# A change to a kernel

A Trainium2 kernel in raw Bass. Each change is traced through the code before it is run; then its result is given, and at the end why.

## The inputs

From the reference program:

~~~python
kernel_name = 'mk_xattn_ffn_d1_seqx_r8_8a0d96'
~~~

The reference program's inputs, by name, type and shape:

~~~text
x: float32 [16, 64, 256]
ctx_2048: float32 [16, 64, 256]
L0_xattn_gamma: float32 []
L0_ffn_w_gate: float32 [1024, 256]
L0_ffn_w_up: float32 [1024, 256]
L0_ffn_w_down: float32 [256, 1024]
L0_ffn_ln_weight: float32 [1024]
~~~

## The kernel

This version passes the check below. Parts that the changes do not touch are left out, as marked.

~~~python
from contextlib import ExitStack
import concourse.bass as bass
from concourse import mybir
ALU = mybir.AluOpType
ACT = mybir.ActivationFunctionType
AX = mybir.AxisListType
F32 = mybir.dt.float32
BF16 = mybir.dt.bfloat16
F16 = mybir.dt.float16
P = 128
B, D, L = 16, 64, 256
HEADS = 8
DH = D // HEADS
ROWS = B * D
T = ROWS // P
BH = P // DH
HALF = BH // 2
HID = 1024
PARTS = 3
REP = DH * PARTS
STACK = REP * PARTS
STACK_M = STACK + PARTS
A_BANKS = 3
MBUF = 4
QT, LT, KC = L // P, L // P, L // P
IC = HID // P
NBUF = 3
LAG = 14
RING = 8
GROUP = 4
SCALE = float(DH) ** -0.5
EPS = 1e-5
RMS_EPS = 1e-6
QP = 127.0
HALF_LOW = 1536.0
ROUND = 12582912.0 + 0x6600
N_W = float(HID * L)
DMA = 16
PE_CTX, PE_M, PE_OTR, PE_RET, PE_ATR = 13, 21, 66, 70, 82
PE_G0, PE_G1, PE_HTR0, PE_HTR1, PE_DOWN = 86, 88, 105, 111, 113
ACT_CTX0, ACT_CTX, ACT_M, ACT_O, ACT_AQ, ACT_AT = -31, 15, 20, 62, 80, 81
ACT_T0, ACT_T1, ACT_SQ, ACT_HQ, ACT_H0, ACT_H1 = 84, 88, 92, 101, 110, 114
DVE_DEN, DVE_NORM, DVE_X1, DVE_LN, DVE_AGGR, DVE_XN, DVE_AMAX = 65, 66, 67, 69, 70, 74, 74
DVE_GU0, DVE_H0, DVE_GU1, DVE_H1, DVE_HMAX, DVE_OUT = 87, 88, 90, 90, 95, 113
POOL_M, DVE_M, DVE_MAX, POOL_RSTD = 22, 23, (0,), 79
POOL_A, POOL_HW0, POOL_HW1, POOL_CR, POOL_H = 85, 97, 98, 99, 104
SP_OUT = 119
QK_AT = (-22, 38, 58, 75, 92, 108, 124)
LOAD_AT = (19, 53, 71, 101, 133, 165, 197)
DVE_STAT, POOL_XHAT, ACT_QK1, POOL_QK1, ACT_QK2, POOL_QK3, QK_STORE = -12, -3, -6, 4, 8, 16, 12
ACT_W, ACT_LNW, SP_X3 = (27, 35), 40, 37
ACT_WS, PE_W, DVE_W = (-8, 40, 56), (30, 51, 57), (30, 54, 56)
POOL_WQ, DVE_WQ = (35, 55, 68), (38, 55, 68)
WB_AT, WB_LAG, WB_BANK, WB_DVE = (43, 54, 59, 63, 73, 79), 0, (1, 1, 0, 1, 1, 0), (0, 1, 0, 1, 0, 1)
BANK_CTX, BANK_M, BANK_OTR, BANK_RET, BANK_ATR, BANK_HTR0, BANK_HTR1, BANK_DOWN = 1, 1, 0, 0, 1, 0, 1, 0
FIRST = -BH
HEAD_WORK, A_WORK, A_FILL, MT_FILL = 14, 5, 3, 3
A_LATE, A_DENSE = 38, 24
A_PAIRS = (15, 18, 20, 23, 26, 28, 30, 33)
PE_M0, ACT_M0, DVE_M0 = 28, 16, 25
PV_LAG = 2
PERIOD = 2 * BH
LAST = (PERIOD * (T - 1) + SP_OUT) // 2 + 2
N = BH * T
def tile_at(m, r):
    u, rest = divmod(m - r, PERIOD)
    return u if rest == 0 and 0 <= u < T else None
def split_at(m, r):
    return QK_AT.index(m - r) + 1 if m - r in QK_AT else None
def half_at(m, r):
    k, rest = divmod(m - r, PERIOD // 2)
    return k if rest == 0 and 0 <= k < 2 * T else None
def unit(n):
    t, i = divmod(n, BH)
    return t, i, HALF * (i // HALF) + 2 * (i % GROUP) + (i % HALF) // GROUP
def a_slot(n):
    return A_PAIRS[n // 2] + n % 2 if n < BH else A_LATE + n - BH if n < A_DENSE else 2 * n
A_AT = {a_slot(n): n for n in range(N)}
assert list(A_AT) == sorted(A_AT) and len(A_AT) == N
def a_unit(n):
    return unit(n)[2] if n >= BH else HALF * (n // HALF) + n % HALF // 2 + GROUP * (n % 2)
def before(n, home):
    return 1 + max([-1] + [k for k in range(n) if home(k) is home(n)])
def b_unit(s):
    return s if s >= BH else s // GROUP * GROUP + (0, 2, 1, 3)[s % GROUP]
def build(nc, x, ctx_in, gamma, w_gate, w_up, w_down, ln_weight, out):
    q_scratch = nc.dram_tensor("q_scratch", (T, DH, PARTS, BH, L), BF16, kind="Internal").ap()
    k_scratch = nc.dram_tensor("k_scratch", (T, PARTS, DH, BH, L), BF16, kind="Internal").ap()
    x_rows = x.rearrange("(g b) d l -> g (b d) l", g=T)
    ctx_rows = ctx_in.rearrange("(g b) d l -> g (b d) l", g=T)
    out_rows = out.rearrange("(g b) d l -> g (b d) l", g=T)
    with ExitStack() as ctx:
        def sb(name, shape, dt=F32):
            return ctx.enter_context(nc.sbuf_tensor(name, shape, dt))
        def ps(name):
            return ctx.enter_context(nc.psum_tensor(name, [P, 512], F32))
        def sem(name):
            return ctx.enter_context(nc.semaphore(name))
# ... lines 99 to 114 left out
        rest = sb("rest", [P, 2, 2, L])
        q_parts = sb("q_parts", [P, T, PARTS, L], BF16)
        k_parts = sb("k_parts", [P, T, PARTS, L], BF16)
        q_stack = sb("q_stack", [STACK_M, NBUF, BH, L], BF16)
        k_stack = sb("k_stack", [STACK_M, NBUF, BH, L], BF16)
        one_rows = sb("one_rows", [PARTS, L], BF16)
        mneg = sb("mneg", [P, MBUF, HALF * QT])
        mrest = sb("mrest", [P, 2, HALF * QT])
        m_parts = sb("m_parts", [P, 2, PARTS, HALF * QT], BF16)
        mt = sb("mt", [STACK, 2, P], BF16)
        pick = sb("pick", [STACK, HALF * QT], BF16)
# ... lines 126 to 149 left out
        k_strips = th[:, :, :].rearrange("p c (j l) -> p (c j) l", l=L)
        gu = sb("gu", [P, 2, 512])
        h = sb("h", [P, HID])
        unused = sb("unused", [P, HID * L // P])
        hw = sb("hw", [P, HID])
        hq = sb("hq", [P, HID])
        hT = sb("hT", [P, IC, P], BF16)
        ssq = sb("ssq", [P, 2])
        hvar = sb("hvar", [P, 1])
        hrms = sb("hrms", [P, 1])
# ... lines 160 to 193 left out
        s_p3 = sem("third_part")
        s_parts = [sem(f"parts_stored{t}") for t in range(1, T)]
        s_ones = sem("ones_loaded")
        s_stack = [sem(f"stack_loaded{i}") for i in range(NBUF)]
# ... lines 198 to 228 left out
        s_gu = sem("gate_used")
        s_h = sem("h_done")
        s_ssq = sem("sum_of_squares")
        s_hw = sem("h_weighted")
# ... lines 233 to 249 left out
        s_wtr = sem("w_transposed")
        s_wT = sem("wT_act")
        s_wTd = sem("wT_dve")
        s_dve = sem("dve_chain")
        s_pool = sem("pool_chain")
        block = ctx.enter_context(nc.Block())
        def low(rows):
            return rows.bitcast(F16)[:, 0::2]
        def half_bank(bank):
            return bank[:, :].bitcast(F16)
        def gate_up(u, c):
            return (psA[0], psA[1]) if (u, c) == (T - 1, 1) else (psG, psU)
        def w_rows(k):
            w, r = divmod(k, 2)
            src = half_bank(banks[WB_BANK[k]])
            if w < 2:
                return wgT[:, w, :, 512 * r:512 * (r + 1)], src.rearrange("p (a b) -> p a b", a=KC)
            return wdT[:, 4 * r:4 * r + 4, :].rearrange("p a b -> p (a b)"), src
        WB = {m: k for k, m in enumerate(WB_AT)}
        def store(eng, t, k, c):
            src, dst = ((k_parts, k_scratch[t, c]), (q_parts, q_scratch[t, :, c]))[k]
            eng.dma_start(dst.rearrange("d b l -> b d l"), src[:, t, c, :]).then_inc(s_parts[t - 1], DMA)
        def first_rest(eng, t, k):
            eng.wait_ge(s_p1, 2 * t + k - 1)
            eng.tensor_tensor(rest[:, t % 2, k, :], (c_sb[:, t, :], xhat[:, t % 4, :])[k],
                              (k_parts, q_parts)[k][:, t, 0, :], ALU.subtract).then_inc(s_r1, 1)
        def split_max(eng, k, link):
            eng.wait_ge(s_red, HALF * (k + 1))
            if k >= 2:
                eng.wait_ge(s_mt, k - 1)
            worst, part = mneg[:, k % MBUF, :], m_parts[:, k % 2]
            link(eng.tensor_copy(part[:, 0, :], worst))
            link(eng.tensor_tensor(mrest[:, k % 2, :], worst, part[:, 0, :], ALU.subtract))
            link(eng.tensor_copy(part[:, 1, :], mrest[:, k % 2, :]))
            eng.tensor_tensor(part[:, 2, :], mrest[:, k % 2, :], part[:, 1, :], ALU.subtract).then_inc(s_ms, 1)
        def third_part(eng, t, k):
            eng.wait_ge(s_p2, 2 * t + k - 1)
            part = (k_parts, q_parts)[k]
            eng.tensor_tensor(part[:, t, 2, :], rest[:, t % 2, k, :], part[:, t, 1, :], ALU.subtract).then_inc(s_p3, 1)
        def weigh(eng, u, c):
            eng.wait_ge(s_h, 2 * u + c + 1)
            if u:
                eng.wait_ge(s_hq, u)
            else:
                eng.wait_ge(s_lnw, 2 * DMA)
            half = slice(c * 512, (c + 1) * 512)
            eng.tensor_tensor(hw[:, half], h[:, half], lnw[:, half], ALU.mult).then_inc(s_hw, 1)
        def load_k(eng, t, a, units):
            rows = k_scratch[t, :, :, units].rearrange("c d b l -> (c d) (b l)")
            eng.dma_start(k_stack[a:STACK:PARTS, t % NBUF, units].rearrange("p b l -> p (b l)"),
                          rows).then_inc(s_stack[t % NBUF], DMA)
        def load_q(eng, t, c, units):
            rows = q_scratch[t, :, :, units].rearrange("d a b l -> (d a) (b l)")
            eng.dma_start(q_stack[REP * c:REP * (c + 1), t % NBUF, units].rearrange("p b l -> p (b l)"),
                          rows).then_inc(s_stack[t % NBUF], DMA)
        def x_group(t):
            return t if t < 2 else 2 + t // 4
        def load_x(eng, g):
            eng.dma_start(c_sb[:, g, :], ctx_rows[g].rearrange("g p l -> p g l")).then_inc(s_c[x_group(g.start)], DMA)
            eng.dma_start(x_sb[:, g, :], x_rows[g].rearrange("g p l -> p g l")).then_inc(s_x[x_group(g.start)], DMA)
        def load_w(eng, k):
            w = (w_gate, w_up, w_down)[k]
            eng.dma_start(w_sb[:, k, :].rearrange("p (c n) -> p c n", c=w.shape[0] // P),
                          w.rearrange("(c p) n -> p c n", p=P)).then_inc(s_w[k], DMA)
        def max_at(m, r, first):
            return 0 if m == first else half_at(m, r) or None
        def load_ones(eng):
            eng.wait_ge(s_rows, 1)
            eng.dma_start(k_stack[STACK:STACK_M].rearrange("p g b l -> p (g b) l"),
                          one_rows[:, :].unsqueeze(1).to_broadcast([PARTS, NBUF * BH, L])).then_inc(s_ones, DMA)
        @block.sync
        def _(sp):
            for t in range(2):
                sp.dma_start(c_sb[:, t, :], ctx_rows[t]).then_inc(s_c[t], DMA)
                sp.dma_start(x_sb[:, t, :], x_rows[t]).then_inc(s_x[t], DMA)
            load_x(sp, slice(2, 4))
            load_w(sp, 0)
            for m in range(2 * FIRST, 2 * LAST):
                if m == SP_X3:
                    load_x(sp, slice(4, T))
                t = split_at(m, QK_STORE)
                if t is not None:
                    for c in range(PARTS):
                        for k in range(1 if t == 1 else 0, 2):
                            sp.wait_ge((s_p1, s_p2, s_p3)[c], 2 * t + k - 1)
                            store(sp, t, k, c)
                if m in LOAD_AT:
                    t = LOAD_AT.index(m) + 1
                    units = slice(0, BH)
                    if t >= NBUF:
                        sp.wait_ge(s_b, BH * (t - NBUF + 1))
                    sp.wait_ge(s_parts[t - 1], 2 * PARTS * DMA)
                    for c in range(PARTS):
                        load_k(sp, t, c, units)
                    for c in range(PARTS):
                        load_q(sp, t, c, units)
                k = half_at(m, ACT_M)
                if k and k >= 2:
                    t, half = divmod(k, 2)
                    sp.wait_ge(s_mtsb, k + 1)
                    sp.dma_start(q_stack[STACK:STACK_M, t % NBUF, half * HALF:(half + 1) * HALF, :]
                                 .rearrange("c b (q l) -> c (b q) l", q=QT), mt[0:PARTS * HALF * QT, k % 2, :]).then_inc(s_mrow[half], DMA)
                u = tile_at(m, SP_OUT)
                if u is not None:
                    sp.wait_ge(s_out, u + 1)
                    sp.dma_start(out_rows[u], y_sb[:, u % 2, :]).then_inc(s_st[u % 2], DMA)
            for i in range(2):
                sp.wait_ge(s_st[i], DMA * (T // 2))
        @block.tensor
        def _(pe):
            read = {}
            def take(bank, reader, count):
                if bank in read:
                    pe.wait_ge(*read[bank])
                elif banks[bank] is psG:
                    pe.wait_ge(s_exp, BH)
                read[bank] = (reader, count)
            def keep_clock(count):
                for _ in range(count):
                    pe.matmul(psB[0][:, :], aT[:, 0, :], wgT[:, 0, 0, 0:512], start=True, stop=True)
            a_banks = psA + [psO]
            b_banks = psB + [psG]
            def a_home(n):
                return a_banks[n % (A_BANKS + 1)] if n < BH else psA[n % A_BANKS]
            def b_home(s):
                return b_banks[s % 3] if s < BH else psB[s % 2]
            def a_free(n):
                if before(n, a_home):
                    pe.wait_ge(s_red, before(n, a_home))
            def b_free(s):
                if before(s, b_home):
                    pe.wait_ge(s_exp, before(s, b_home))
            def idle_work(count):
                for _ in range(count):
                    pe.matmul(psB[0][:, 0:KC * P], aT[:, 0, :], aT[:, :, :].rearrange("p a b -> p (a b)"), start=True, stop=True)
            def strips(bh):
                rows = slice(32 * (bh // GROUP), 32 * (bh // GROUP) + 32)
                return xhat[rows, 0, :], k_strips[rows, bh % GROUP, :]
            pe.wait_ge(s_aT0, 1)
            idle_work(HEAD_WORK)
            pe.wait_ge(s_ident, 3)
            for m in range(2 * FIRST, 2 * LAST):
                n, after = divmod(m, 2)
                k = A_AT.get(m)
                if k is not None and k < BH and k % 2 == 0:
# ... lines 395 to 401 left out
                    for qt in range(QT):
                        for j in range(2):
# ... lines 404 to 406 left out
                            if qt == QT - 1:
                                mm.then_inc(s_a, 1)
                    if m < PE_M0:
                        idle_work(A_FILL)
                if k is not None and k >= BH:
                    t, i, bh = unit(k)
                    if i == 0:
                        pe.wait_ge(s_stack[t % NBUF], 2 * PARTS * DMA * ((t + NBUF - 1) // NBUF))
                    a_free(k)
                    for qt in range(QT):
# ... lines 417 to 438 left out
                if after and BH <= b < N:
                    t, i, bh = unit(b)
                    if b == BH:
                        pe.wait_ge(s_ones, DMA)
                    if i % HALF == 0:
                        pe.wait_ge(s_mrow[i // HALF], DMA * t)
                    b_free(b)
                    for lt in range(LT):
# ... lines 447 to 469 left out
                if t is not None:
                    take(BANK_CTX, s_vt, 2 * (t + 1))
                    pe.wait_ge(s_c[x_group(t)], DMA)
                    for lt in range(LT):
                        mm = pe.transpose(banks[BANK_CTX][:, lt * P:(lt + 1) * P], c_sb[:, t, lt * P:(lt + 1) * P], ident[:, :])
                    mm.then_inc(s_ctr, 1)
                k = max_at(m, PE_M, PE_M0)
                if k is not None:
                    take(BANK_M, s_mtsb, k + 1)
                    pe.wait_ge(s_ms, k + 1)
                    pe.transpose(banks[BANK_M][0:PARTS * HALF * QT, 0:P // 2].bitcast(BF16),
                                 m_parts[:, k % 2].rearrange("p c n -> p (c n)"), ident_b[:, :]).then_inc(s_mt, 1)
                    if k == 0:
                        idle_work(MT_FILL)
                if m in PE_W:
                    w = PE_W.index(m)
                    take(1, s_wm, w + 1)
                    pe.wait_ge(s_ws, w + 1)
                    pe.matmul(psU[:, 0:1], ones[:, :], wsum[:, w:w + 1], start=True, stop=True).then_inc(s_wt, 1)
                if m in WB:
                    k = WB[m]
                    bank = half_bank(banks[WB_BANK[k]])
                    take(WB_BANK[k], (s_wT, s_wTd)[WB_DVE[k]], WB_DVE[:k + 1].count(WB_DVE[k]))
                    w, r = divmod(k, 2)
                    pe.wait_ge(s_wq, w + 1)
# ... lines 495 to 497 left out
                            at = (4 * r + row) * L + kc * P
                        else:
                            ic, hc = 4 * r + j // 2, j % 2
                            at = hc * HID + ic * P
                        mm = pe.transpose(bank[:, j * P:(j + 1) * P], low(w_sb[:, w, at:at + P]), ident_h[:, :])
                    mm.then_inc(s_wtr, 1)
                u = tile_at(m, PE_OTR)
                if u is not None:
                    take(BANK_OTR, s_on, 2 * (u + 1))
                    pe.wait_ge(s_oev, u + 1)
                    for k in range(4):
                        mm = pe.transpose(banks[BANK_OTR][:, k * P:(k + 1) * P], o_sb[:, k * P:(k + 1) * P], ident[:, :])
                    mm.then_inc(s_otr, 1)
                u = tile_at(m, PE_RET)
                if u is not None:
                    take(BANK_RET, s_x1, u + 1)
                    pe.wait_ge(s_on, 2 * (u + 1))
                    for qt in range(QT):
                        mm = pe.transpose(banks[BANK_RET][:, qt * P:(qt + 1) * P],
                                          on[:, qt].rearrange("p a b d -> p (a b d)"), ident[:, :])
                    mm.then_inc(s_ret, 1)
                u = tile_at(m, PE_ATR)
                if u is not None:
                    take(BANK_ATR, s_aT, u + 1)
                    pe.wait_ge(s_aq, u + 1)
                    for kc in range(KC):
                        mm = pe.transpose(half_bank(banks[BANK_ATR])[:, kc * P:(kc + 1) * P], low(aq[:, kc * P:(kc + 1) * P]), ident_h[:, :])
                    mm.then_inc(s_atr, 1)
                for c, r in ((0, PE_G0), (1, PE_G1)):
                    u = tile_at(m, r)
                    if u is not None:
                        if c == 0:
                            pe.wait_ge(s_aT, u + 1)
                            pe.wait_ge(s_wT, WB_DVE.count(0))
                            pe.wait_ge(s_wTd, WB_DVE.count(1))
                        if (u, c) == (T - 1, 1):
                            pe.wait_ge(s_red, N)
                        for w, bank, done, reader in ((0, gate_up(u, c)[0], s_g, s_gu), (1, gate_up(u, c)[1], s_u, s_h)):
                            if (u, c) != (T - 1, 1):
                                take(w, reader, 2 * u + c + 1)
                            for kc in range(KC):
                                mm = pe.matmul(bank[:, :], aT[:, kc, :], wgT[:, w, kc, c * 512:(c + 1) * 512],
                                               start=(kc == 0), stop=(kc == KC - 1))
                            mm.then_inc(done, 1)
                        if (u, c) == (T - 1, 1):
                            keep_clock(4)
                            pe.wait_ge(s_h, 2 * T - 1)
                            keep_clock(4)
                            pe.wait_ge(s_h, 2 * T)
                            keep_clock(6)
                            pe.wait_ge(s_hmax, T)
                            keep_clock(2)
                u = tile_at(m, PE_HTR0)
                if u is not None and u < T - 1:
                    pe.wait_ge(s_hq, u + 1)
                    take(BANK_HTR0, s_hT, u + 1)
                    for ic in range(IC):
                        mm = pe.transpose(half_bank(banks[BANK_HTR0])[:, ic * P:(ic + 1) * P],
                                          low(hq[:, ic * P:(ic + 1) * P]), ident_h[:, :])
                    mm.then_inc(s_htr, 1)
                for c, r in ((0, PE_HTR0), (1, PE_HTR1)):
                    if tile_at(m, r) == T - 1:
                        pe.wait_ge((s_hq_last, s_hq)[c], (1, T)[c])
                        take((BANK_HTR0, BANK_HTR1)[c], (s_hT_last, s_hT)[c], (1, T)[c])
                        for j in range(4):
                            ic = 4 * c + j
                            mm = pe.transpose(half_bank(banks[(BANK_HTR0, BANK_HTR1)[c]])[:, j * P:(j + 1) * P],
                                              low(hq[:, ic * P:(ic + 1) * P]), ident_h[:, :])
                        mm.then_inc(s_htr, 1)
                u = tile_at(m, PE_DOWN)
                if u is not None:
                    take(BANK_DOWN, s_out, u + 1)
                    for ic in range(IC):
                        if ic == 0 and u == T - 1:
                            pe.wait_ge(s_hT_last, 1)
                        elif ic == (0 if u < T - 1 else IC // 2):
                            pe.wait_ge(s_hT, u + 1)
                        mm = pe.matmul(banks[BANK_DOWN][:, 0:L], hT[:, ic, :], wdT[:, ic, :], start=(ic == 0), stop=(ic == IC - 1))
                    mm.then_inc(s_y, 1)
        @block.scalar
        def _(act):
            load_ones(act)
            for m in range(2 * FIRST, 2 * LAST):
                n, after = divmod(m, 2)
                b = n - LAG
                if after and 0 <= b < N:
                    act.wait_ge(s_b, b + 1)
                    if b >= RING:
                        act.wait_ge(s_pv, (b - RING) // GROUP + 1)
                    bank = (psB + [psG])[b % 3] if b < BH else psB[b % 2]
                    act.activation(probs[:, b_unit(b) % RING, :], bank[:, :], ACT.Exp, scale=SCALE).then_inc(s_exp, 1)
                t = split_at(m, ACT_QK1)
                if t is not None:
                    act.wait_ge(s_c[x_group(t)], DMA)
                    act.activation(k_parts[:, t, 0, :], c_sb[:, t, :], ACT.Copy).then_inc(s_p1, 1)
                    act.wait_ge(s_xhat, t)
                    act.activation(q_parts[:, t, 0, :], xhat[:, t % 4, :], ACT.Copy).then_inc(s_p1, 1)
                t = split_at(m, ACT_QK2)
                if t is not None:
                    for k in range(2):
                        act.wait_ge(s_r1, 2 * t + k - 1)
                        act.activation((k_parts, q_parts)[k][:, t, 1, :], rest[:, t % 2, k, :], ACT.Copy).then_inc(s_p2, 1)
                t = split_at(m, QK_STORE)
                if t == 1:
                    for c in range(PARTS):
                        act.wait_ge((s_p1, s_p2, s_p3)[c], 2 * t - 1)
                        store(act, t, 0, c)
                if m in ACT_W:
                    load_w(act, ACT_W.index(m) + 1)
                if m == ACT_LNW:
                    act.dma_start(lnw[:, :], ln_weight.partition_broadcast(P)).then_inc(s_lnw, DMA)
                    act.dma_start(gam[:, :], gamma.partition_broadcast(P)).then_inc(s_lnw, DMA)
                if m in ACT_WS:
                    k = ACT_WS.index(m)
                    act.wait_ge(s_w[k], DMA)
                    act.activation(unused[:, :], w_sb[:, k, :], ACT.Abs,
                                   accum_out=wsum[:, k:k + 1]).then_inc(s_ws, 1)
                    act.wait_ge(s_ws, k + 1)
                k = max_at(m, ACT_M, ACT_M0)
                if k is not None:
                    act.wait_ge(s_mt, k + 1)
                    if k == 0:
                        act.wait_ge(s_pick, 2)
                    elif k == 2 or k == 3:
                        act.wait_ge(s_b, HALF * (k - 1))
                    elif k >= 4:
                        act.wait_ge(s_mrow[k % 2], DMA * (k // 2 - 1))
                    act.activation(mt[0:PARTS * HALF * QT, k % 2, :], banks[BANK_M][0:PARTS * HALF * QT, 0:P // 2].bitcast(BF16),
                                   ACT.Copy).then_inc(s_mtsb, 1)
                u = tile_at(m, ACT_O)
                if u is not None:
                    act.wait_ge(s_pv, (BH // GROUP) * (u + 1))
                    if u:
                        act.wait_ge(s_otr, u)
                    act.activation(o_sb[:, :], psO[:, :], ACT.Copy).then_inc(s_oev, 1)
                if m - WB_LAG in WB and not WB_DVE[WB[m - WB_LAG]]:
                    k = WB[m - WB_LAG]
                    act.wait_ge(s_wtr, k + 1)
                    dst, src = w_rows(k)
                    act.activation(dst, src, ACT.Identity, bias=-HALF_LOW).then_inc(s_wT, 1)
                u = tile_at(m, ACT_AQ)
                if u is not None:
                    act.wait_ge(s_asig, u + 1)
                    if u:
                        act.wait_ge(s_atr, u)
                    act.activation(aq[:, :], xn[:, :], ACT.Identity, bias=ROUND, scale=a_sig[:, 0:1]).then_inc(s_aq, 1)
                u = tile_at(m, ACT_AT)
                if u is not None:
                    act.wait_ge(s_atr, u + 1)
                    if u:
                        act.wait_ge(s_u, 2 * u)
                    act.activation(aT[:, :, :].rearrange("p a b -> p (a b)"), half_bank(banks[BANK_ATR])[:, 0:KC * P], ACT.Identity,
                                   bias=-HALF_LOW).then_inc(s_aT, 1)
                for c, r in ((0, ACT_T0), (1, ACT_T1)):
                    u = tile_at(m, r)
                    if u is not None:
                        act.wait_ge(s_g, 2 * u + c + 1)
                        act.wait_ge(s_tsc, u + 1)
                        if u:
                            act.wait_ge(s_gu, 2 * u + c - 1)
                        act.activation(th[:, c, :], gate_up(u, c)[0][:, :], ACT.Tanh, scale=tscale[:, 0:1]).then_inc(s_th, 1)
                u = tile_at(m, ACT_SQ)
                if u is not None:
                    if u:
                        act.wait_ge(s_cr, u)
                    if u < T - 1:
                        act.wait_ge(s_h, 2 * u + 2)
                        act.activation(unused[:, 0:HID], h[:, :], ACT.Square, accum_out=ssq[:, 0:1]).then_inc(s_ssq, 1)
                    else:
                        for c in range(2):
                            act.wait_ge(s_h, 2 * u + c + 1)
                            act.activation(unused[:, c * 512:(c + 1) * 512], h[:, c * 512:(c + 1) * 512], ACT.Square,
                                           accum_out=ssq[:, c:c + 1]).then_inc(s_ssq, 1)
                u = tile_at(m, ACT_HQ)
                if u is not None:
                    act.wait_ge(s_hsig, u + 1)
# ... lines 674 to 676 left out
                    act.activation(hq[:, first:HID], hw[:, first:HID], ACT.Identity, bias=ROUND,
                                   scale=h_sig[:, 0:1]).then_inc(s_hq, 1)
                u = tile_at(m, ACT_H0)
                if u is not None and u < T - 1:
                    act.wait_ge(s_htr, u + 1)
                    if u:
                        act.wait_ge(s_y, u)
                    act.activation(hT[:, :, :].rearrange("p a b -> p (a b)"), half_bank(banks[BANK_HTR0]),
                                   ACT.Identity, bias=-HALF_LOW).then_inc(s_hT, 1)
                if tile_at(m, ACT_H1) == T - 1:
                    act.wait_ge(s_htr, T + 1)
                    act.wait_ge(s_y, T - 1)
                    act.activation(hT[:, IC // 2:IC, :].rearrange("p a b -> p (a b)"),
                                   half_bank(banks[BANK_HTR1])[:, 0:HID // 2], ACT.Identity, bias=-HALF_LOW).then_inc(s_hT, 1)
                t = 0 if m == ACT_CTX0 else tile_at(m, ACT_CTX) or None
                if t is not None:
                    act.wait_ge(s_ctr, t + 1)
# ... lines 694 to 701 left out
        def _(dve):
            links = [0]
            def link(ins):
                links[0] += 1
                ins.then_inc(s_dve, 1)
                dve.wait_ge(s_dve, links[0])
# ... lines 708 to 712 left out
            dve.tensor_reduce(strip[:, :], ident[:, :].rearrange("p (g j e) -> p j g e", j=GROUP, e=DH), AX.XY, ALU.max).then_inc(s_strip, 1)
            dve.tensor_reduce(pick[0:PARTS * HALF * QT, :], ident[0:PARTS * HALF * QT, 0:PARTS * HALF * QT]
                              .rearrange("p (c i) -> p i c", c=PARTS), AX.X, ALU.max).then_inc(s_pick, 1)
            for t in range(2):
                dve.wait_ge(s_x[t], DMA)
                link(dve.bn_stats(stats[:, t, :], x_sb[:, t, :]))
                dve.bn_aggr(mv[:, t, :], stats[:, t, :]).then_inc(s_xvar, 1)
# ... lines 720 to 722 left out
            for m in range(2 * FIRST, 2 * LAST):
                t = split_at(m, DVE_STAT)
                if t is not None and t >= 2:
                    dve.wait_ge(s_x[x_group(t)], DMA)
                    link(dve.bn_stats(stats[:, t, :], x_sb[:, t, :]))
                    dve.bn_aggr(mv[:, t, :], stats[:, t, :]).then_inc(s_xvar, 1)
                n = A_AT.get(m - 1)
                if n is not None:
# ... lines 731 to 736 left out
                    dve.tensor_reduce(mneg[:, k % MBUF, QT * (bh % HALF):QT * (bh % HALF + 1)],
                                      bank[:, :].rearrange("p (q l) -> p q l", q=QT), AX.X, ALU.max,
                                      negate=True).then_inc(s_red, 1)
                k = max_at(m, DVE_M, DVE_M0)
                if k in DVE_MAX:
                    split_max(dve, k, link)
                if m in DVE_W:
                    w = DVE_W.index(m)
                    dve.wait_ge(s_wt, w + 1)
                    link(dve.tensor_scalar(wmean[:, w:w + 1], psU[:, 0:1], 1.0 / N_W, EPS, ALU.mult, ALU.max))
                    if w == 0:
                        link(dve.tensor_scalar(whalf[:, :], wmean[:, 0:1], 0.5, None, ALU.mult))
                    dve.reciprocal(winv[:, w:w + 1], wmean[:, w:w + 1]).then_inc(s_wm, 1)
                if m in DVE_WQ:
                    k = DVE_WQ.index(m)
                    dve.wait_ge(s_wr, k + 1)
                    dve.tensor_scalar(w_sb[:, k, :], w_sb[:, k, :], ROUND - 1.0, ROUND + 1.0, ALU.max,
                                      ALU.min).then_inc(s_wq, 1)
                if m - WB_LAG in WB and WB_DVE[WB[m - WB_LAG]]:
                    k = WB[m - WB_LAG]
                    dve.wait_ge(s_wtr, k + 1)
                    dst, src = w_rows(k)
                    dve.tensor_scalar(dst, src, HALF_LOW, None, ALU.subtract).then_inc(s_wTd, 1)
                u = tile_at(m, DVE_DEN)
                if u is not None:
                    dve.wait_ge(s_otr, u + 1)
# ... lines 763 to 765 left out
                    dve.reciprocal(rden[:, :, :, :], o[:, :, :, :, DH]).then_inc(s_den, 1)
                u = tile_at(m, DVE_NORM)
                if u is not None:
                    dve.wait_ge(s_den, u + 1)
# ... lines 770 to 772 left out
                    for a in range(2):
                        dve.tensor_tensor(on[:, :, a], o[:, a, :, :, 0:DH],
                                          rden[:, a].unsqueeze(3).to_broadcast([P, QT, HALF, DH]),
                                          ALU.mult).then_inc(s_on, 1)
                u = tile_at(m, DVE_X1)
                if u is not None:
                    dve.wait_ge(s_ret, u + 1)
                    if u == 0:
                        dve.wait_ge(s_lnw, 2 * DMA)
                    dve.scalar_tensor_tensor(out=x1[:, u % 2, :], in0=banks[BANK_RET][:, 0:L], scalar=gam[:, 0:1],
                                             in1=x_sb[:, u, :], op0=ALU.mult, op1=ALU.add).then_inc(s_x1, 1)
                u = tile_at(m, DVE_LN)
                if u is not None:
                    dve.wait_ge(s_x1, u + 1)
                    if u:
                        dve.wait_ge(s_var2, u)
                    dve.bn_stats(stats2[:, :], x1[:, u % 2, :]).then_inc(s_stat2, 1)
                u = tile_at(m, DVE_AGGR)
                if u is not None:
                    dve.wait_ge(s_stat2, u + 1)
                    if u:
                        dve.wait_ge(s_xn, u)
                    dve.bn_aggr(mv2[:, :], stats2[:, :]).then_inc(s_var2, 1)
                u = tile_at(m, DVE_XN)
                if u is not None:
                    dve.wait_ge(s_rstd2, u + 1)
                    if u:
                        dve.wait_ge(s_aq, u)
                    dve.tensor_scalar(xn[:, :], x1[:, u % 2, :], mv2[:, 0:1], rstd2[:, 0:1], ALU.subtract,
                                      ALU.mult).then_inc(s_xn, 1)
                u = tile_at(m, DVE_AMAX)
                if u is not None:
                    dve.wait_ge(s_xn, u + 1)
                    if u:
                        dve.wait_ge(s_asig, u)
                    dve.tensor_reduce(a_max[:, :], xn[:, :], AX.X, ALU.max,
                                      apply_absolute_value=True).then_inc(s_amax, 1)
                    if u == T - 1:
                        dve.wait_ge(s_amax, u + 1)
                        link(dve.tensor_scalar(a_inv[:, :], a_max[:, :], EPS, 1.0 / QP, ALU.max, ALU.mult))
                        dve.wait_ge(s_aq, u)
                        dve.reciprocal(a_sig[:, :], a_inv[:, :]).then_inc(s_asig, 1)
                for c, r in ((0, DVE_GU0), (1, DVE_GU1)):
                    u = tile_at(m, r)
                    if u is not None:
                        dve.wait_ge(s_th, 2 * u + c + 1)
                        dve.scalar_tensor_tensor(out=gu[:, c, :], in0=th[:, c, :], scalar=1.0,
                                                 in1=gate_up(u, c)[0][:, :],
                                                 op0=ALU.add, op1=ALU.mult).then_inc(s_gu, 1)
                for c, r in ((0, DVE_H0), (1, DVE_H1)):
                    u = tile_at(m, r)
                    if u is not None:
                        dve.wait_ge(s_gu, 2 * u + c + 1)
                        dve.wait_ge(s_u, 2 * u + c + 1)
                        if u:
                            dve.wait_ge(s_ssq, u)
                            dve.wait_ge(s_hw, 2 * u)
                        dve.tensor_tensor(h[:, c * 512:(c + 1) * 512], gate_up(u, c)[1][:, :], gu[:, c, :], ALU.mult).then_inc(s_h, 1)
                u = tile_at(m, DVE_HMAX)
                if u is not None:
                    if u == T - 1:
                        weigh(dve, u, 1)
                    dve.wait_ge(s_hw, 2 * u + 2)
                    if u:
                        dve.wait_ge(s_hsig, u)
                    dve.tensor_reduce(h_max[:, :], hw[:, :], AX.X, ALU.max, apply_absolute_value=True).then_inc(s_hmax, 1)
                    if u == T - 1:
                        dve.wait_ge(s_hmax, u + 1)
                        dve.wait_ge(s_cr, u + 1)
                        link(dve.tensor_scalar(h_inv[:, :], h_max[:, :], cr127[:, 0:1], EPS / QP, ALU.mult, ALU.max))
                        link(dve.reciprocal(h_rec[:, :], h_inv[:, :]))
                        dve.wait_ge(s_hq, u)
                        dve.wait_ge(s_out, u)
                        dve.tensor_tensor(h_sig[:, :], h_rec[:, :], cr[:, :], ALU.mult).then_inc(s_hsig, 1)
                        dve.tensor_tensor(yscale[:, :], h_inv[:, :], wmean[:, 2:3], ALU.mult).then_inc(s_ysc, 1)
                        dve.wait_ge(s_hsig, u + 1)
                        dve.wait_ge(s_htr, u)
                        dve.tensor_scalar(hq[:, 0:HID // 2], hw[:, 0:HID // 2], h_sig[:, 0:1], ROUND, ALU.mult,
                                          ALU.add).then_inc(s_hq_last, 1)
                        dve.wait_ge(s_htr, T)
                        dve.wait_ge(s_y, u)
                        dve.tensor_scalar(hT[:, 0:IC // 2, :].rearrange("p a b -> p (a b)"), half_bank(banks[BANK_HTR0])[:, 0:HID // 2],
                                          HALF_LOW, None, ALU.subtract).then_inc(s_hT_last, 1)
                u = tile_at(m, DVE_OUT)
                if u is not None:
                    dve.wait_ge(s_y, u + 1)
                    dve.wait_ge(s_ysc, u + 1)
                    if u >= 2:
                        dve.wait_ge(s_st[u % 2], DMA * (u // 2))
                    dve.scalar_tensor_tensor(out=y_sb[:, u % 2, :], in0=banks[BANK_DOWN][:, 0:L], scalar=yscale[:, 0:1],
                                             in1=x1[:, u % 2, :], op0=ALU.mult, op1=ALU.add).then_inc(s_out, 1)
        @block.gpsimd
        def _(pool):
            links = [0]
            def link(ins):
                links[0] += 1
                ins.then_inc(s_pool, 1)
                pool.wait_ge(s_pool, links[0])
# ... lines 871 to 884 left out
            def k_of_strip(j):
                pool.tensor_scalar(k_strips[:, j, :], c_sb[:, 0, :], strip[:, j:j + 1], 0.0, ALU.mult, ALU.add).then_inc(s_km, 1)
            def inverse(t):
                pool.wait_ge(s_xvar, t + 1)
                link(pool.tensor_scalar(rstd[:, t:t + 1], mv[:, t, 1:2], 1.0, EPS, ALU.mult, ALU.add))
                pool.tensor_tensor(rstd[:, t:t + 1], rstd[:, t:t + 1], neg_half[:, t:t + 1], ALU.pow).then_inc(s_rstd, 1)
            pool.wait_ge(s_const, 3)
            pool.wait_ge(s_strip, 1)
            pool.wait_ge(s_c[0], DMA)
            k_of_strip(0)
            inverse(0)
# ... lines 896 to 898 left out
            for m in range(2 * FIRST, 2 * LAST):
                n, after = divmod(m, 2)
                t = split_at(m, POOL_XHAT)
                if t is not None:
                    if t >= 2:
# ... lines 904 to 912 left out
                    pool.wait_ge(s_xhat, t)
                t = split_at(m, POOL_QK3)
                if t is not None:
                    for k in range(2):
                        third_part(pool, t, k)
                t = split_at(m, POOL_QK1)
                if t is not None:
                    pool.wait_ge(s_xhat, t)
                    for k in range(2):
                        if t >= 3:
                            pool.wait_ge(s_p3, 2 * t + k - 5)
                        first_rest(pool, t, k)
                if m in POOL_WQ:
                    k = POOL_WQ.index(m)
                    pool.wait_ge(s_wm, k + 1)
                    pool.tensor_scalar(w_sb[:, k, :], w_sb[:, k, :], winv[:, k:k + 1], ROUND, ALU.mult,
                                       ALU.add).then_inc(s_wr, 1)
                k = half_at(m, POOL_M)
                if k and k not in DVE_MAX:
                    split_max(pool, k, link)
                u = tile_at(m, POOL_RSTD)
                if u is not None:
                    pool.wait_ge(s_var2, u + 1)
                    link(pool.tensor_scalar(rstd2[:, :], mv2[:, 1:2], 1.0, EPS, ALU.mult, ALU.add))
                    pool.tensor_tensor(rstd2[:, :], rstd2[:, :], neg_half[:, 0:1], ALU.pow).then_inc(s_rstd2, 1)
                u = tile_at(m, POOL_A)
                if u is not None:
                    if u < T - 1:
# ... lines 941 to 957 left out
                    link(pool.tensor_scalar(hscale2[:, :], hscale2[:, :], 1.0 / HID, 0.0, ALU.mult, ALU.add))
                for c, r in ((0, POOL_HW0), (1, POOL_HW1)):
                    u = tile_at(m, r)
                    if u is not None and 2 * u + c < 2 * T - 1:
                        weigh(pool, u, c)
                u = tile_at(m, POOL_CR)
                if u is not None:
                    pool.wait_ge(s_ssq, u + 1)
# ... lines 966 to 983 left out
_INS = ["x", "ctx_2048", "L0_xattn_gamma", "L0_ffn_w_gate", "L0_ffn_w_up", "L0_ffn_w_down", "L0_ffn_ln_weight"]
def kernel(**inputs):
# ... lines 986 to 991 left out
    for name in _INS:
        a = _np.ascontiguousarray(inputs[name])
        arrays[f"in_{name}_dram"] = a
        args.append(nc.dram_tensor(f"in_{name}_dram", a.shape, _mybir.dt.from_np(a.dtype), kind="ExternalInput").ap())
    args.append(nc.dram_tensor("out_0_dram", (B, D, L), F32, kind="ExternalOutput").ap())
# ... lines 997 to 1000 left out
~~~

## The check

Each version is built for the chip and then run in the instruction-level simulator with its race detector on. The run must end, and the outputs must be finite and agree with the reference within bounds. A version can fail by a data race, a semaphore race, a deadlock, NaN or inf, wrong values, a read of memory that it has not written, or a refusal by the build. The simulator fills memory that was never written with NaN and refuses most reads of bytes that still belong to an earlier tile. The race detector takes semaphore waits and drains, with what follows from them, as order. Queue order serves between TensorE's matmuls and transposes, except in the row-tile case below; on another engine it does not order a compute instruction's write after an earlier compute instruction's read, whatever the distance. It also counts as data races, when nothing orders them, two engines on one PSUM bank and 32-partition quadrant, reads included; two matmuls from different row tiles of one tiling mode into one bank and quadrant; and two Pool instructions in which different Q7 cores both read or both write the same 16 partitions, the cores being counted from each operand's start partition. A wait on an engine's compute instruction covers its earlier compute instructions. Most reads of SBUF or PSUM bytes last written under another tensor's name are refused, padding included.

## Change 1, to the kernel above

~~~diff
--- before.py
+++ after.py
@@ -827,7 +827,7 @@
                         if u:
                             dve.wait_ge(s_ssq, u)
                             dve.wait_ge(s_hw, 2 * u)
-                        dve.tensor_tensor(h[:, c * 512:(c + 1) * 512], gate_up(u, c)[1][:, :], gu[:, c, :], ALU.mult).then_inc(s_h, 1)
+                        dve.scalar_tensor_tensor(out=h[:, c * 512:(c + 1) * 512], in0=gate_up(u, c)[1][:, :], scalar=1.0, in1=gu[:, c, :], op0=ALU.mult, op1=ALU.mult, accum_out=ssq[:, 0:1]).then_inc(s_h, 1)
                 u = tile_at(m, DVE_HMAX)
                 if u is not None:
                     if u == T - 1:
~~~

### Trace

1. One hunk, in the vector block's `DVE_H0`/`DVE_H1` loop. `tensor_tensor(h half = bank * gu, MULT)` becomes `scalar_tensor_tensor` with `scalar=1.0`, `op0=MULT`, `op1=MULT` and a new output `accum_out=ssq[:, 0:1]`. Touched: `h`, `gate_up(u, c)[1]` (psU, or psA[1] for the last half), `gu`, `ssq` column 0 and `s_h`. The waits are unchanged.

2. Value and operands. (bank * 1.0) * gu equals bank * gu in fp32, so `h` keeps its values. One tensor input is in PSUM and one in SBUF, which respects the limit of one PSUM tensor input per Vector instruction in the Trainium skill (PSUM). `scalar_tensor_tensor` with a PSUM `in1` and a float scalar already appears at `DVE_GU0`. `ssq` is `[P, 2]` F32, so the slice `[:, 0:1]` is a `[P, 1]` F32 target in bounds. For accumulator outputs, the Trainium skill describes them as a second write by the same Vector instruction (VectorE, held instructions). It does not list which operations take one, so a small risk of refusal by the build stays open.

3. Who else uses `ssq` column 0? The scalar engine writes it at `ACT_SQ`: for u < T-1 with `accum_out=ssq[:, 0:1]`, and for u = T-1 with `accum_out=ssq[:, c:c + 1]`, c = 0 then 1. Pool waits `s_ssq, u + 1` at `POOL_CR`; its reads are in lines left out. The vector engine was no writer of `ssq` before the change. Numbers: ROWS = 1024, T = 8, BH = 16, PERIOD = 32.

4. Are the two vector writes of one tile ordered? For u = 0, H0 runs at m = 88, GU1 and H1 at m = 90, with the GU loop ahead of the H loop. H1 waits `s_gu, 2 * u + c + 1` = 2, which only GU1 can bring. GU1 is queued after H0, and a wait on an engine's compute instruction covers its earlier compute instructions. The two writes are ordered.

5. First tile against the scalar engine, u = 0: H0 and H1 raise `s_h` to 1 and 2. The Square at m = 92 waits `s_h, 2 * u + 2` = 2, so it overwrites column 0 after both vector writes. Pool then sees the sum of squares through `s_ssq` = 1. The vector engine's stray sum is dead data here.

6. Middle tile, u = 3: H0 at m = 184 waits `s_ssq, 3`, so the Square of tile 2 is finished. Could Pool still be reading column 0 for tile 2? `DVE_OUT` of tile 2 is at m = 177, earlier in the vector queue, and waits `s_ysc, 3`. The increments of `s_ysc` by tiles below 7 lie in unprinted lines, presumably Pool's after its read. That point is not settled from print and carries no weight.

7. Last tile, u = 7. H0 at m = 312 raises `s_h` to 15. H1 at m = 314 waits `s_gu` 16, `s_u` 16, `s_ssq` 7 and `s_hw` 14, then writes column 0. The scalar engine at m = 316 takes the `else` branch: c = 0 waits `s_h, 2 * u + c + 1` = 15, then writes `ssq[:, 0:1]`. Only afterwards does c = 1 wait 16.

8. Does anything put H1(7) before or after the c = 0 Square? Forward: 15 is reached by H0 alone, so the Square does not wait for H1. The other earlier scalar waits are `s_cr, 7`, about tile 6, and the Tanh waits on `s_g` 16, which comes from TensorE and implies nothing of H1. Backward: H1's `s_ssq` wait is 7, met by tiles 0 to 6, while the c = 0 Square brings 8. Its `s_gu` 16 goes back to GU1 and `s_th` 16, that is the Tanh at m = 312, queued before the Square. `s_hw` 14 is finished by tile 6. Neither direction closes.

9. So two engines write the same bytes, `ssq[:, 0:1]`, unordered on every schedule. If H1 lands second, column 0 holds a plain sum of the second half of `h`, not the squares of the first half, and the RMS for tile 7 is wrong; that value fault depends on timing and comes behind the race.

10. Remaining places: `h` itself keeps its guards, `s_ssq, u` and `s_hw, 2 * u`. The count of `s_h` is unchanged at one increment per half, so the PE waits on `s_h` at 15 and 16 are still met. No deadlock arises.

11. Weighing: the unordered writes of `ssq` column 0 by H1(7) and the first split Square are certain from printed lines. A build refusal of the accumulator form is the lesser possibility, and wrong values are subordinate. The forecast is a data race reported in the last tile.

Verdict before the run: it fails with a data race (chance of passing: 4 in 100).

### Result

The version failed with a data race.

~~~text
RaceCondition: Single-core race (core 0)
WRITE(ssq) without proper synchronization with prior op READ(ssq) which is Pool instruction #285, but this WRITE is only synchronized with Pool instructions through #278.
Prior Instruction I-4049 :  PL TensorScalarPtr wait:S[sum_of_squares]>=8 out=[dt.float32@hvar_set:[[1, 128], [1, 1]]] in=[dt.float32@ssq_set:[[2, 128], [1, 1]], dt.float32@hscale2_set:[[1, 128], [1, 1]], 0.000001] op0=AluOpType.mult reverse0=False op1=AluOpType.add reverse1=False apply_transpose=False is_tensor_scalar_addr=False is_scalar_tensor_tensor=False is_tensor_tensor_scan=False negate_second_output=False  update:S[pool_chain]++1
Current Instruction I-3382 : DVE TensorScalarPtr wait:S[h_weighted]>=14 out=[dt.float32@h_set+512:[[1024, 128], [1, 512]], dt.float32@ssq_set:[[2, 128], [1, 1]]] in=[dt.float32@psA1_set:[[512, 128], [1, 512]], 1, dt.float32@gu_set+512:[[1024, 128], [1, 512]]] op0=AluOpType.mult reverse0=False op1=AluOpType.mult reverse1=False apply_transpose=False is_tensor_scalar_addr=False is_scalar_tensor_tensor=True is_tensor_tensor_scan=False negate_second_output=False  update:S[h_done]++1
~~~

## Trying a fix

Steps 7 to 9 found it: DVE I-3382 is H1(7), writing `ssq` column 0 with `s_ssq` awaited only to 7. Pool's I-4049 reads that column after `s_ssq` 8. The accumulator needs bytes unused until `s_h` 16; column 1 qualifies without another wait.

~~~diff
--- before.py
+++ after.py
@@ -828,5 +828,5 @@
                             dve.wait_ge(s_ssq, u)
                             dve.wait_ge(s_hw, 2 * u)
-                        dve.scalar_tensor_tensor(out=h[:, c * 512:(c + 1) * 512], in0=gate_up(u, c)[1][:, :], scalar=1.0, in1=gu[:, c, :], op0=ALU.mult, op1=ALU.mult, accum_out=ssq[:, 0:1]).then_inc(s_h, 1)
+                        dve.scalar_tensor_tensor(out=h[:, c * 512:(c + 1) * 512], in0=gate_up(u, c)[1][:, :], scalar=1.0, in1=gu[:, c, :], op0=ALU.mult, op1=ALU.mult, accum_out=ssq[:, 1:2]).then_inc(s_h, 1)
                 u = tile_at(m, DVE_HMAX)
                 if u is not None:
~~~

The scalar engine writes column 1 only at tile 7, after `s_h` 16, which follows every vector write there. Earlier Pool reads of it would have met unwritten memory in the passing kernel; the last read, in left-out lines, likely follows `s_ssq` 9. H0 and H1 are ordered through `s_gu`. Counts and space stay as they were. The remaining risk is a hidden fault in the accumulator form, which the build already accepted, so a pass is likely. Chance of passing: 93 in 100.

The patched version passed the check.

The run confirms that moving the accumulator to column 1 removes the conflict; the patched version was not run on a chip. This cures the fault, keeps the fused form and adds no wait. It gives up only the column: the vector sum still has no printed reader, and the second-half Square overwrites it in the last tile. That Pool's last read of column 1 follows `s_ssq` 9 was a guess at left-out lines, marked as likely. That Pool does not read the column earlier also rests on left-out lines, since it assumes that none of them fills column 1 before the last tile.

## Why change 1 failed

The rule is the check's own: a read and a write of the same bytes on two engines need a chain of waits or drains that puts one after the other. Before the change, the printed lines wrote `ssq` only by the Square, and Pool's read waited for it.

A chip could be harmed (not run): its engines are ordered only by semaphores, and an H1 write landing between the Square and the Pool read would feed a wrong value into the RMS.

The trace in hindsight. The forecast was right, and steps 7 and 8 decided it. The message names Pool's read rather than the Square's write that the trace paired with H1(7); both conflicts come from that one unguarded write, and the patched version has neither on column 0.

Step 8, "The other earlier scalar waits are `s_cr, 7`": incomplete, as the Tanh lines also wait `s_tsc` 8 and `s_gu` 14; `s_gu` 14 does not imply H1(7), and the increments of `s_tsc` are unprinted.

Step 9, "If H1 lands second, column 0 holds a plain sum": the sum is a guess about the accumulator, and the RMS is wrong only if H1 lands before Pool's read.

Step 6 rested on left-out `s_ysc` lines. The printed instruction with two outputs settles step 2's doubt about the build. Step 2 misquotes its page, which counts an op that also writes out its accumulator as two instructions, not as one with a second write; the forecast does not rest on it.

To carry over. When an instruction gains an accumulator output into a shared buffer, check it against every reader and writer of those bytes, above all in a last trip that splits the work and lets consumers start after its first half.
